# A change to a kernel

A Trainium2 kernel in raw Bass. Each change is traced through the code before it is run; then its result is given, and at the end why.

## The inputs

From the reference program:

~~~python
kernel_name = 'mk_seq_preln_d1_jaxref_r8_62a4be'
~~~

The reference program's inputs, by name, type and shape:

~~~text
L0_attn_hidden_states: float32 [8, 512, 128]
L0_attn_Wq: float32 [128, 1024]
L0_attn_Wk: float32 [128, 1024]
L0_attn_Wv: float32 [128, 1024]
L0_attn_Wo: float32 [1024, 128]
L0_attn_rel_bias: float32 [32, 16]
L0_ffn_keys: float32 [16, 128]
L0_ffn_w1: float32 [16, 512, 128]
L0_ffn_b1: float32 [16, 512]
L0_ffn_w2: float32 [16, 128, 512]
L0_ffn_b2: float32 [16, 128]
L0_ffn_rw: float32 [16, 128]
L0_ffn_rb: float32 [16]
~~~

## The kernel

This version passes the check below. Parts that the changes do not touch are left out, as marked.

~~~python
from contextlib import ExitStack
import concourse.bass as bass
from concourse import mybir
F32 = mybir.dt.float32
F32R = mybir.dt.float32r
BF16 = mybir.dt.bfloat16
U32 = mybir.dt.uint32
I32 = mybir.dt.int32
ALU = mybir.AluOpType
ACT = mybir.ActivationFunctionType
AX = mybir.AxisListType
P = 128
DH = 64
TC = 4
TOP = 4
EPS = 1e-5
BIG = 3.0e38
def layer_kernel(nc, x, wq, wk, wv, wo, rel_bias, onehot, ident, expert_no, before_tok, region, home_row, pad,
                 block_no, upto, seg_row, par_step, experts, b2, keys_t, rw_t, rb, out):
    T, D = x.shape
    S = TC * P
    NB = T // S
    LAST = NB - 1
    NCH = T // P
    H = wq.shape[1] // DH
    NPR = H // 2
    NE = rb.shape[1]
    F = experts.shape[2] * P // (P + D + 1)
    FC = F // P
    NBUCKET = rel_bias.shape[0]
    ROLL = 2 * S
    STRIP = S + (TC - 1) * P
    NEAR = 3 * P
    FAR = (STRIP - NEAR) // 2
    VW = 2 * P
    TILES = 2 * TC
    CHUNKS = NPR * TILES
    VISITS = NPR * TC
    BK = P // TC
    BC = 2
    BLK = BC * P
    REGION = T + BLK
    UN = 8
    NBLK = (T * TOP + NE * (BLK - 1)) // BLK
    NTAB = -(-NBLK // UN) * UN
    REST = (NBLK - 1) // UN
    END = NBLK - REST * UN
    NSEG = 2 * NE
    EARLY = 4 * UN
    assert EARLY <= ((T - S) * TOP - NE * (BLK - 1)) // BLK
    PEEL = 2 * UN
    LAG = 2
    BCH = 512 // BLK
    W2, B1, B2 = F, 2 * F, 2 * F + FC
    EW = B2 + D
    CH_D = TC // 2
    SUM_D, SUM_P = TOP * CH_D, TOP
    YB = 4
    LD_EX = NE * 2 * 16
    LD_R = 11 * 16
    with ExitStack() as ctx:
        def sb(name, shape, dt=F32, stack=ctx):
            return stack.enter_context(nc.sbuf_tensor(name, shape, dt))
        def sem(name):
            return ctx.enter_context(nc.semaphore(name))
        x_all = sb("x_all", [P, NCH, D])
# ... lines 67 to 80 left out
        eno = sb("eno", [P, NE])
        region_sb = sb("region_sb", [P, NE])
        carry = sb("carry", [P, NE])
        home_sb = sb("home_sb", [P, NCH, TOP])
        pad_sb = sb("pad_sb", [P, BC * (D + 1)])
        blkno_sb = sb("blkno_sb", [1, NTAB])
        upto_sb = sb("upto_sb", [1, NE, NE])
        par_at = sb("par_at", [1, NTAB], I32)
# ... lines 89 to 104 left out
        wt = sb("wt", [P, NCH, TOP])
# ... lines 106 to 109 left out
        free = sb("free", [P, TC, NE])
        slotf = sb("slotf", [P, TC, TOP])
        slot = sb("slot", [P, TC * TOP], I32)
        copies = sb("copies", [P, TC, 2, D + 1])
        PROBS = 2 * TC * S
        AHEAD = max(0, NE * EW - (H - 1) * STRIP)
        shared = sb("shared", [P, AHEAD + H * STRIP + PROBS])
# ... lines 117 to 144 left out
        far_sb = late[:, P:P + 2 * H].rearrange("p (a h) -> p a h", a=2)
        roll_dram = nc.dram_tensor("roll_dram", [H, ROLL], F32, kind="Internal").ap()
        pt_dram = nc.dram_tensor("pt_dram", [2, 2, P, TC, TC * 2 * BK], F32, kind="Internal").ap()
        xs_dram = nc.dram_tensor("xs_dram", [NE * REGION + BLK, D + 1], F32, kind="Internal").ap()
        y_dram = nc.dram_tensor("y_dram", [TOP * T, D], F32, kind="Internal").ap()
        y_rows = y_dram.rearrange("(n p k c) d -> n p k c d", p=P, k=TOP, c=TC)
        banks = [ctx.enter_context(nc.psum_tensor(f"bank{n}", [P, 512], F32)) for n in range(8)]
        ps_s, ps_t, ps_a, ps_o = banks[0:4], banks[4:6], banks[6], banks[7]
        ld_x0, ld_x1, ld_x, ld_c, ld_i, ld_w = sem("ld_x0"), sem("ld_x1"), sem("ld_x"), sem("ld_c"), sem("ld_i"), [sem(f"ld_w{n}") for n in "kqv"]
# ... lines 154 to 167 left out
        c_rdy, c_cp, o_rdy, res_rdy = (sem(n) for n in ("c_rdy", "c_cp", "o_rdy", "res_rdy"))
# ... lines 169 to 172 left out
        diff_rdy, idxf_rdy, ev_rdy, es_rdy, ei_rdy, wt_rdy = (sem(n) for n in (
            "diff_rdy", "idxf_rdy", "ev_rdy", "es_rdy", "ei_rdy", "wt_rdy"))
        pick_rdy, mask_rdy, rank_rdy, free_rdy, carry_rdy, sel_rdy, slotf_rdy, slot_rdy = (sem(n) for n in (
            "pick_rdy", "mask_rdy", "rank_rdy", "free_rdy", "carry_rdy", "sel_rdy", "slotf_rdy", "slot_rdy"))
        copy_rdy, sent = sem("copy_rdy"), [sem("sent_even"), sem("sent_odd")]
        ld_ex, tab, at_rdy = sem("ld_ex"), sem("tab"), sem("at_rdy")
        FIRST, OTHERS = slice(0, VW), slice(VW, H * DH)
        def far_strips(a, first, end):
            return strips[:, first:end, a * (FAR + NEAR):a * (FAR + NEAR) + FAR]
        def far_bias(a, first, end):
            return far_sb[:, a, first:end].unsqueeze(2).broadcast_to([P, end - first, FAR])
        def pair_after(b, i, k):
            return divmod(b * NPR + i + k, NPR)
        def before(b, i, k):
            return divmod(b * NPR + i - k, NPR)
        def score_bank(v, hh):
            return ps_s[(2 * v + hh) % 4]
        def route_bank(n):
            return ps_a if n == LAST else ps_t[1]
# ... lines 192 to 196 left out
        def exists(b):
            return b >= 0
        def goes_on(b):
            return b <= LAST
# ... lines 201 to 228 left out
        SCATTERS = TC * TOP
        SENT = SCATTERS // 2 * 16
        def route_pool(pool, n, stage_no):
            if stage_no == "rstd":
                if n:
                    for parity in range(2):
                        pool.wait_ge(sent[parity], n * SENT)
                    pool.nop(nofuse=True)
                pool.wait_ge(ve2, n + 1)
                pool.tensor_tensor(rstd[:, 1], var_eps[:, 1], minus_half[:], ALU.pow).then_inc(rstd2, 1)
            elif stage_no == "copy":
                if n == 0:
                    pool.wait_ge(ld_r, LD_R)
                pool.wait_ge(xn2, (n + 1) * TC)
                pool.nop(nofuse=True)
                pool.tensor_copy(copies[:, :, 1, 0:D], copies[:, :, 0, 0:D]).then_inc(copy_rdy, 1)
                pool.tensor_copy(copies[:, :, :, D], home_sb[:, bass.ds(n * TC, TC), 0:2]).then_inc(copy_rdy, 1)
            else:
                k, c = stage_no // TC, stage_no % TC
                if stage_no == 0:
                    pool.wait_ge(copy_rdy, n * 4 + 2)
                    pool.wait_ge(slot_rdy, n + 1)
                    pool.nop(nofuse=True)
                if k >= 2 and c == 0:
                    pool.wait_ge(sent[k % 2], n * SENT + SENT // 2)
                    pool.nop(nofuse=True)
                    pool.tensor_copy(copies[:, :, k % 2, D:D + 1], home_sb[:, bass.ds(n * TC, TC), k:k + 1])\
                        .then_inc(copy_rdy, 1)
                    pool.wait_ge(copy_rdy, n * 4 + k + 1)
                    pool.nop(nofuse=True)
                pool.indirect_dma_start(xs_dram, bass.IndirectOffsetOnAxis(
                    ap=slot[:, c * TOP + k:c * TOP + k + 1], axis=0), copies[:, c, k % 2, :], None).then_inc(sent[k % 2], 16)
        def moments_of(dve, n, q, stage_no, st, mv, ve):
            if stage_no == 0:
                for c in range(TC):
                    dve.bn_stats(stats[:, q, c, :], x_all[:, bass.ds(n * TC + c, 1), :]).then_inc(st, 1)
            elif stage_no == 1:
                dve.wait_ge(st, (n + 1) * TC)
# ... lines 267 to 339 left out
        ROUTE_STAGES = 17
        def early_table(dve, stage_no):
# ... lines 342 to 364 left out
            elif stage_no == 4:
                dve.wait_ge(tab, 8)
                dve.tensor_scalar(par_at[:, 0:EARLY], eob[:], float(NE - 1), float(EW), ALU.min, ALU.mult).then_inc(at_rdy, 1)
                dve.tensor_tensor(past, past, jump16[:].unsqueeze(1).broadcast_to([1, EARLY, NE]), ALU.mult).then_inc(tab, 1)
            else:
                dve.wait_ge(tab, 9)
                dve.tensor_reduce(hops16[:], past, AX.X, ALU.add).then_inc(tab, 1)
                dve.wait_ge(tab, 10)
                dve.scalar_tensor_tensor(row_at[:, 0:EARLY], blkno_sb[:, 0:EARLY], float(BLK), hops16[:], ALU.mult, ALU.add)\
                    .then_inc(at_rdy, 1)
        EARLY_TABLE = {5: (0, 1), 6: (2, 3), 7: (4, 5)}
        ROUTE_DVE = {2: (0, 1, 2), 3: (3,), 4: (7, 8, 9), 5: (15, 16)}
        ROUTE_DVE_LATE = {3: (4, 5, 6), 4: (13, 14), 5: (10, 11, 12)}
        ROUTE_PE = {3: 0}
        ROUTE_PE_MID = {3: 1, 4: 2}
        ROUTE_ACT = {3: 0, 5: 1}
        ROUTE_POOL = {(2, 2): ("rstd",), (3, 2): ("copy",)}
        SCATTER_AT = [(5, 0), (5, 1)] + [(i, v) for i in (6, 7, 8, 9) for v in range(3)] + [(10, 0), (10, 1)]
        assert len(SCATTER_AT) == SCATTERS and NPR == 8
# ... lines 384 to 395 left out
        def _(sp):
            sp.dma_start(x_all[:, 0:TC, :], x[0:S].rearrange("(n p) d -> p n d", p=P)).then_inc(ld_x0, 16)
            sp.dma_start(onehot_sb, onehot.rearrange("n (a m) -> n a m", a=2)).then_inc(ld_c, 16)
            sp.dma_start(rb_sb[:], rel_bias).then_inc(ld_c, 16)
            sp.dma_start(idn[:], ident).then_inc(ld_i, 16)
            for n, w in enumerate((wk, wq, wv)):
                sp.dma_start(stage[n], w).then_inc(ld_w[n], 16)
            sp.wait_ge(roll_cp, 2)
            sp.dma_start(roll_dram.rearrange("h (a m) -> h a m", a=2), roll_sb).then_inc(roll_st, 16)
            sp.wait_ge(roll_st, 16)
            def load_strips(g):
                sp.dma_start(strips[:, g * TC:(g + 1) * TC, FAR:FAR + NEAR],
                             bass.AP(roll_dram.tensor, g * TC * ROLL + FAR, [[1, P], [ROLL, TC], [1, NEAR]]))\
                    .then_inc(ld_strip[g], 16)
            def load_expert(e):
                sp.dma_start(params[:, e * EW:e * EW + B2], experts[e]).then_inc(ld_ex, 16)
                sp.dma_start(params[:, e * EW + B2:(e + 1) * EW], b2[e:e + 1, :].broadcast_to([P, D])).then_inc(ld_ex, 16)
            load_strips(0)
            sp.dma_start(x_all[:, TC:2 * TC, :], x[S:2 * S].rearrange("(n p) d -> p n d", p=P)).then_inc(ld_x1, 16)
            for to, src in ((keys_sb, keys_t), (rw_sb, rw_t), (lrow, rb.broadcast_to([P, NE])), (eno, expert_no), (before_sb, before_tok),
                            (region_sb, region), (carry, region), (home_sb, home_row.rearrange("p (n k) -> p n k", k=TOP)),
                            (pad_sb, pad), (blkno_sb, block_no),
                            (upto_sb, upto.rearrange("o (a b) -> o a b", a=NSEG)[:, 0:NE, 0:NE])):
                sp.dma_start(to[:], src).then_inc(ld_r, 16)
            load_strips(1)
            sp.dma_start(wo_sb[:], wo.rearrange("(n p) d -> p n d", p=P)).then_inc(ld_wo, 16)
            for g in range(2, H // TC):
                load_strips(g)
            def turn_weights(b, i):
                n = b * NPR + i
                for v in range(2):
                    sp.wait_ge(tr_rdy, 4 * n + 2 * v + 2)
                    if n >= 2:
                        sp.wait_ge(pt_rd[v], 16 * (n - 1))
                    for a in range(TC):
                        sp.dma_start(pt_dram[n % 2, v].rearrange("(k c) a e -> a c k e", k=TC)[a],
                                     turned[a * BK:(a + 1) * BK, v].rearrange("c k j h r -> c k (j h r)")).then_inc(pt_wr[v], 16)
                if n:
                    sp.wait_ge(c_rdy, n)
                for v in range(2):
                    sp.wait_ge(pt_wr[v], 64 * (n + 1))
                    sp.dma_start(pt_d[:, v].rearrange("p a j h r -> p (a j h r)"),
                                 pt_dram[n % 2, v].rearrange("p a e -> p (a e)")).then_inc(pt_rd[v], 16)
            def free_to(b, i):
                return AHEAD if b < LAST else AHEAD + 2 * STRIP * (i + 1)
            loaded = [0]
            def step(b, i):
                turn_weights(b, i)
                n = b * NPR + i + 1
                if 2 <= n < NB:
                    sp.dma_start(x_all[:, n * TC:(n + 1) * TC, :],
                                 x[n * S:(n + 1) * S].rearrange("(n p) d -> p n d", p=P)).then_inc(ld_x, 16)
                if b == LAST:
                    sp.wait_ge(neg_rdy, LAST * CHUNKS + (i + 1) * TILES)
                for _ in range(2 if b == LAST else 1 if b == 1 else 0):
                    if loaded[0] < NE and (loaded[0] + 1) * EW <= free_to(b, i):
                        load_expert(loaded[0])
                        loaded[0] += 1
            run_steps(step, lambda: None)
            assert loaded[0] == NE
        @block.gpsimd
        def _(pool):
            pool.memset(minus_half[:], -0.5).then_inc(half_rdy, 1)
            pool.memset(ones[:], 1.0).then_inc(one_rdy, 1)
            pool.memset(ones_bf[:], 1.0).then_inc(one_rdy, 1)
            pool.wait_ge(half_rdy, 1)
            def rsqrt(n):
                pool.wait_ge(ve_rdy, n + 1)
                pool.tensor_tensor(rstd[:, 0], var_eps[:, 0], minus_half[:], ALU.pow).then_inc(rstd_rdy, 1)
            def normalise_probs(b, i, v):
                pool.wait_ge(rinv_rdy, b * VISITS + i * TC + v + 1)
                pool.nop(nofuse=True)
                for hh in range(2):
                    tile = prob[:, v, hh, :]
                    pool.tensor_scalar(tile, tile, rinv[:, 2 * v + hh:2 * v + hh + 1], 1.0, ALU.mult, ALU.mult)\
                        .then_inc(norm_rdy, 1)
            def step(b, i):
                for v in range(TC):
                    normalise_probs(b, i, v)
                    if b == 0 and i < NPR // 2:
                        a, h = v % 2, H // 2 + 2 * i + v // 2
                        pool.tensor_copy(far_strips(a, h, h + 1), far_bias(a, h, h + 1)).then_inc(far_late, 1)
                    if (i, v) == (0, 3) and b < LAST:
                        rsqrt(b + 1)
                    for n, q in scatters_at(b, i, v):
                        route_pool(pool, n, q)
                    if exists(b - 1):
                        for stage_no in ROUTE_POOL.get((i, v), ()):
                            route_pool(pool, b - 1, stage_no)
            rsqrt(0)
            pool.wait_ge(far_cp, 1)
            run_steps(step, lambda: None)
        @block.scalar
        def _(act):
            def tokens_hi(n):
                act.wait_ge(xt_rdy, n + 1)
                act.activation(xnt_hi[:], ps_t[1][:], ACT.Copy).then_inc(xhi_rdy, 1)
            def keys_hi(b, i, bank):
                act.wait_ge(k_rdy, b * NPR + i + 1)
                act.activation(k_hi[:, i % 2, :], bank[:], ACT.Copy).then_inc(khi_rdy, 1)
# ... lines 496 to 514 left out
            def step(b, i):
                one, two, up = before(b, i, 1), before(b, i, 2), pair_after(b, i, 1)
                if exists(two[0]):
                    context(*two)
                if i == NPR - 1 and b < LAST:
                    tokens_hi(b + 1)
                exps(b, i, 0, 0)
                exps(b, i, 0, 1)
                if exists(one[0]):
                    weights_t(*one, 2, 0)
                if (b, i) == (0, 0):
                    values(0, 0, ps_t[1])
                if goes_on(up[0]):
                    values(*up, ps_a)
                if exists(one[0]):
                    weights_t(*one, 2, 1)
                    weights_t(*one, 3, 0)
                if goes_on(up[0]):
                    queries_hi(*up, ps_a)
                if exists(one[0]):
                    weights_t(*one, 3, 1)
                if goes_on(up[0]):
                    keys_hi(*up, ps_t[0])
                exps(b, i, 1, 0)
                if i in ROUTE_ACT and exists(b - 1):
                    route_act(act, b - 1, ROUTE_ACT[i])
                exps(b, i, 1, 1)
                for v in (2, 3):
                    for hh in range(2):
                        exps(b, i, v, hh)
            def drain():
                context(LAST, NPR - 2)
                for v in (2, 3):
                    for hh in range(2):
                        weights_t(LAST, NPR - 1, v, hh)
                context(LAST, NPR - 1)
            def weights_hi(n, cols):
                act.activation(w_hi[n][:, cols], stage[n][:, cols], ACT.Copy).then_inc(w_hi_rdy, 1)
# ... lines 553 to 609 left out
            def later_turn(b, i):
                return b * NPR + i > 0
# ... lines 612 to 661 left out
            def step(b, i):
                up = pair_after(b, i, 1)
                scores(b, i, 0, 0)
                scores(b, i, 0, 1)
                extras(b, i)
                reciprocal(b, i, 0)
                scores(b, i, 1, 0)
                scores(b, i, 1, 1)
                turn_blocks(b, i, 0)
                if goes_on(up[0]):
                    queries_lo(*up, ps_a)
                    keys_lo(*up, ps_t[0])
                scores(b, i, 2, 0)
                reciprocal(b, i, 1)
                scores(b, i, 2, 1)
                scores(b, i, 3, 0)
                turn_blocks(b, i, 1)
                scores(b, i, 3, 1)
                reciprocal(b, i, 2)
                late_extras(b, i)
                reciprocal(b, i, 3)
            def drain():
                residual(LAST)
# ... lines 685 to 803 left out
            def step(b, i):
                one, two, up = before(b, i, 1), before(b, i, 2), pair_after(b, i, 1)
                n = b * NPR + i
                scores(b, i, 0)
                scores(b, i, 1)
                if exists(one[0]):
                    weights_t(*one, 2, 0)
                if n == 0:
                    pe.wait_ge(w_lo_rdy, 3)
                    project_v(0, ps_t[1])
                if n == 1:
                    pe.wait_ge(w_lo_rdy, 6)
                if n == 2:
                    pe.wait_ge(ld_wo, 16)
                if exists(two[0]):
                    project_out(*two)
                if goes_on(up[0]):
                    if up[0] > b:
                        pe.wait_ge(xlo_rdy, up[0] + 1)
                    project_v(up[1], ps_a)
                if exists(one[0]):
                    weights_t(*one, 2, 1)
                    weights_t(*one, 3, 0)
                if goes_on(up[0]):
                    pe.wait_ge(v_cp, n + 2)
                    project_q(up[1], ps_a)
                if exists(one[0]):
                    weights_t(*one, 3, 1)
                if goes_on(up[0]):
                    if exists(one[0]):
                        pe.wait_ge(pt_cp, 4 * n - 1)
                    project_k(up[1], ps_t[0])
                aside(b, i)
                scores(b, i, 2)
                scores(b, i, 3)
                aside_mid(b, i)
                if exists(one[0]):
                    if goes_on(up[0]):
                        pe.wait_ge(qlo_rdy, n + 2)
                    weigh(*one)
            def drain():
                weights_t(LAST, NPR - 1, 2, 0)
                project_out(LAST, NPR - 2)
                weights_t(LAST, NPR - 1, 2, 1)
                weights_t(LAST, NPR - 1, 3, 0)
                weights_t(LAST, NPR - 1, 3, 1)
                weigh(LAST, NPR - 1)
                project_out(LAST, NPR - 1)
# ... lines 852 to 882 left out
        hops = sb("hops", [1, NTAB - EARLY])
        rowf = sb("rowf", [1, NTAB - EARLY])
        warm = sb("warm", [P, TC])
        xb = sb("xb", [P, UN, BC, D + 1])
        yb = sb("yb", [P, UN, BC, D])
        home = sb("home", [P, UN, BC], I32)
        xbt_hi = sb("xbt_hi", [P, 2, BLK], F32R)
        xbt_lo = sb("xbt_lo", [P, 2, BLK], F32R)
        w1_hi = sb("w1_hi", [P, 2, F], F32R)
        w1_lo = sb("w1_lo", [P, 2, F], F32R)
        act_h = sb("act_h", [P, 2, FC, BLK])
        yk = shared[:, 0:YB * TOP * S].rearrange("p (a k c d) -> p a k c d", k=TOP, c=TC, d=D)
        ps_xt, ps_y, ps_h = banks[0], banks[1], (banks[2:4], banks[4:6])
        def hidden_bank(q, f):
            return ps_h[q % 2][f // BCH][:, f % BCH * BLK:(f % BCH + 1) * BLK]
# ... lines 898 to 902 left out
        hh_rdy, gelu_rdy = sem("hh_rdy"), sem("gelu_rdy")
        y_mm, home_rdy, yb_rdy = sem("y_mm"), sem("home_rdy"), sem("yb_rdy")
        y_sent = [sem(f"y_sent{j}") for j in range(UN)]
        ld_y = [[sem(f"ld_y{a}_{k}") for k in range(TOP)] for a in range(YB)]
        weighed, sum_d, sum_p = sem("weighed"), sem("sum_d"), sem("sum_p")
        st_out = sem("st_out")
        def starts(m, lag):
            return not isinstance(m, int) or m >= lag
        def run_blocks(eng, step, drain, regs=None, table=None, rest=None):
            def keep():
                for j in range(LAG if regs else 0):
                    eng.reg_mov(regs[j], regs[UN + j])
            def load(it):
                for q in range(0, UN if regs else 0, 4):
                    eng.load(regs[LAG + q:LAG + q + 4], table[0:1, bass.ds(it * UN + q, 4)])
            for it in range(PEEL // UN):
                if it:
                    keep()
                load(it)
                for j in range(UN):
                    step(it * UN + j, j)
            for first, end in ((PEEL // UN, EARLY // UN), (EARLY // UN, REST)):
                if first == EARLY // UN and rest:
                    rest()
                with eng.Fori(first, end) as it:
                    keep()
                    load(it)
                    for j in range(UN):
                        step(it * UN + j, j)
            keep()
            load(REST)
            for j in range(END):
                step(REST * UN + j, j)
            drain()
        TAIL_PE = {1: 0, 2: 1, 4: 2}
        TAIL_ACT = {1: 0, 3: 1}
        TAIL_DVE = {2: (4, 5, 6), 3: (7, 8, 9), 4: (10, 11, 13, 14), 5: (12, 15, 16)}
        TAIL_POOL = {m: (2 * m - 4, 2 * m - 3) for m in range(2, 2 + SCATTERS // 2)}
        TAIL_TABLE = {6 + n: n for n in range(8)}
        PADS = 12
        block = ctx.enter_context(nc.Block())
        @block.sync
        def _(sp):
            def load_table():
                sp.dma_start(xs_dram[NE * REGION:NE * REGION + BLK, :].rearrange("(p c) d -> p (c d)", c=BC), pad_sb[:])\
                    .then_inc(ld_pad, 16)
                for to, src in ((upto_all, upto.rearrange("o (a b) -> o a b", a=NSEG)), (seg_sb, seg_row), (step_sb, par_step)):
                    sp.dma_start(to[:], src).then_inc(ld_tab, 16)
            ends_at = [sp.alloc_register(f"end{e}") for e in range(4)]
            rows = [sp.alloc_register(f"row{j}") for j in range(LAG + UN)]
            def fill_up():
                sp.wait_ge(pad_rdy, 1)
                for e in range(NE):
                    if e % 4 == 0:
                        sp.load(ends_at, pad_at[0:1, e:e + 4])
                    end = sp.snap(ends_at[e % 4], min_val=0, max_val=NE * REGION - BLK)
                    sp.dma_start(xs_dram[bass.ds(end, BLK), :].rearrange("(p c) d -> p (c d)", c=BC), pad_sb[:])\
                        .then_inc(pads_sent, 16)
            def step(m, j):
                if isinstance(m, int) and m == UN:
                    load_table()
                if isinstance(m, int) and m == PADS:
                    fill_up()
                if not isinstance(m, int) or m >= UN:
                    sp.wait_ge(xbt_rdy, m - UN + 1)
                    sp.wait_ge(home_rdy, m - UN + 1)
                row = sp.snap(rows[LAG + j], min_val=0, max_val=NE * REGION)
                sp.dma_start(xb[:, j], xs_dram[bass.ds(row, BLK), :].rearrange("(p c) d -> p c d", c=BC)).then_inc(ld_xb[j], 16)
            def rest():
                sp.wait_ge(at_rdy, 4)
                sp.wait_ge(ld_pad, 16)
                for parity in range(2):
                    sp.wait_ge(sent[parity], NB * SENT)
                sp.wait_ge(pads_sent, NE * 16)
            sp.wait_ge(at_rdy, 2)
            for parity in range(2):
                sp.wait_ge(sent[parity], LAST * SENT)
            run_blocks(sp, step, lambda: None, rows, row_at, rest)
            for j in range(UN):
                sp.wait_ge(y_sent[j], BC * 16 * (REST + (1 if j < END else 0)))
            def fetch(n):
                for k in range(TOP):
                    sp.dma_start(yk[:, n % YB, k], y_rows[n, :, k]).then_inc(ld_y[n % YB][k], 16)
            for n in range(YB):
                fetch(n)
            for n in range(NB):
                sp.wait_ge(sum_d, (n + 1) * SUM_D)
                sp.wait_ge(sum_p, (n + 1) * SUM_P)
                sp.dma_start(out[n * S:(n + 1) * S, :].rearrange("(n p) d -> p n d", p=P),
                             x_all[:, n * TC:(n + 1) * TC, :]).then_inc(st_out, 16)
                if n + YB < NB:
                    fetch(n + YB)
            sp.wait_ge(st_out, 16 * NB)
        @block.gpsimd
        def _(pool):
            route_pool(pool, LAST, "rstd")
            route_pool(pool, LAST, "copy")
            def step(m, j):
                pool.wait_ge(home_rdy, m + 1)
                pool.wait_ge(yb_rdy, m + 1)
                pool.nop(nofuse=True)
                for c in range(BC):
                    pool.indirect_dma_start(y_dram, bass.IndirectOffsetOnAxis(ap=home[:, j, c:c + 1], axis=0), yb[:, j, c, :],
                                            None, bounds_check=TOP * T - 1, oob_is_err=False).then_inc(y_sent[j], 16)
                if isinstance(m, int):
                    for q in TAIL_POOL.get(m, ()):
                        route_pool(pool, LAST, q)
            run_blocks(pool, step, lambda: None)
            for n in range(NB):
                here = x_all[:, n * TC + CH_D:(n + 1) * TC, :]
                for k in range(TOP):
                    pool.wait_ge(weighed, (n * TOP + k + 1) * (TC - CH_D))
                    if k:
                        pool.wait_ge(sum_p, n * SUM_P + k)
                    pool.tensor_tensor(here, here, yk[:, n % YB, k, CH_D:TC, :], ALU.add).then_inc(sum_p, 1)
        @block.scalar
        def _(act):
            act.activation(warm[:], minus_half[:], ACT.Gelu)
            act.wait_ge(at_rdy, 2)
            act.wait_ge(ld_ex, LD_EX)
            at = [act.alloc_register(f"a_at{j}") for j in range(LAG + UN)]
            def turned_hi(m, q):
                act.wait_ge(xbt_rdy, m + 1)
                act.activation(xbt_hi[:, q % 2, :], ps_xt[:, 0:BLK], ACT.Copy).then_inc(xbhi_rdy, 1)
            def weights_hi(m, q):
                w = act.snap(at[LAG + q], min_val=0, max_val=(NE - 1) * EW)
                act.activation(w1_hi[:, q % 2, :], params[:, bass.ds(w, F)], ACT.Copy).then_inc(w1hi_rdy, 1)
            def gelu(m, q):
                w = act.snap(at[LAG + q], min_val=0, max_val=(NE - 1) * EW)
                for f in range(FC):
                    if f % BCH == 0:
                        act.wait_ge(hh_rdy, m * (FC // BCH) + f // BCH + 1)
                    act.activation(act_h[:, q % 2, f, :], hidden_bank(q, f), ACT.Gelu,
                                   bias=params[:, bass.ds(w + (B1 + f), 1)]).then_inc(gelu_rdy, 1)
            def step(m, j):
                turned_hi(m, j)
                weights_hi(m, j)
                if isinstance(m, int) and m in TAIL_ACT:
                    route_act(act, LAST, TAIL_ACT[m])
                if starts(m, 1):
                    gelu(m - 1, j - 1)
            def drain():
                gelu(NBLK - 1, END - 1)
            run_blocks(act, step, drain, at, par_at, lambda: act.wait_ge(at_rdy, 4))
            for n in range(NB):
                for k in range(TOP):
                    act.wait_ge(ld_y[n % YB][k], 16 * (n // YB + 1))
                    for c in range(CH_D, TC):
                        rows = yk[:, n % YB, k, c, :]
                        act.activation(rows, rows, ACT.Copy, scale=wt[:, n * TC + c, k:k + 1]).then_inc(weighed, 1)
        @block.vector
        def _(dve):
            def table(stage_no):
                new = slice(NE, NSEG)
                if stage_no == 0:
                    dve.tensor_copy(pad_at[:], carry[0:1, :]).then_inc(pad_rdy, 1)
                    dve.scalar_tensor_tensor(fill[:], carry[0:1, :], float(BLK - 1), region_sb[0:1, :], ALU.add, ALU.subtract)\
                        .then_inc(tab2, 1)
                    dve.wait_ge(tab2, 1)
                    dve.tensor_scalar(nblk_i[:], fill[:], BLK.bit_length() - 1, None, ALU.logical_shift_right).then_inc(tab2, 1)
                    dve.wait_ge(tab2, 2)
                    dve.tensor_copy(nall[:], nblk_i[:]).then_inc(tab2, 1)
# ... lines 1065 to 1115 left out
            def finish(m, q):
                j = q % UN
                w = dve.snap(at[LAG + q], min_val=0, max_val=(NE - 1) * EW)
                dve.wait_ge(ld_xb[j], 16 * ((m - j) // UN + 1) if isinstance(m, int) else (m - j) * (16 // UN) + 16)
                dve.tensor_copy(home[:, j, :], xb[:, j, :, D]).then_inc(home_rdy, 1)
                dve.wait_ge(y_mm, m + 1)
                dve.tensor_tensor(yb[:, j], ps_y[:, 0:BC * D].rearrange("p (c d) -> p c d", d=D),
                                  params[:, bass.ds(w + B2, D)].unsqueeze(1).broadcast_to([P, BC, D]), ALU.add)\
                    .then_inc(yb_rdy, 1)
            def step(m, j):
                if not isinstance(m, int) or m >= UN:
                    dve.wait_ge(y_sent[j], (m - j) * (BC * 16 // UN))
                turned_lo(m, j)
                weights_lo(m, j)
                if isinstance(m, int):
                    for stage_no in TAIL_DVE.get(m, ()):
                        route_dve(dve, LAST, stage_no)
                    if m in TAIL_TABLE:
                        table(TAIL_TABLE[m])
                if starts(m, LAG):
                    finish(m - LAG, j - LAG)
            def drain():
                finish(NBLK - 2, END - 2)
                finish(NBLK - 1, END - 1)
            dve.wait_ge(at_rdy, 2)
            dve.wait_ge(ld_ex, LD_EX)
            run_blocks(dve, step, drain, at, par_at, lambda: dve.wait_ge(at_rdy, 4))
            for n in range(NB):
                for k in range(TOP):
                    dve.wait_ge(ld_y[n % YB][k], 16 * (n // YB + 1))
                    for c in range(CH_D):
                        if k:
                            dve.wait_ge(sum_d, n * SUM_D + (k - 1) * CH_D + c + 1)
                        here = x_all[:, n * TC + c, :]
                        dve.scalar_tensor_tensor(here, yk[:, n % YB, k, c, :], wt[:, n * TC + c, k:k + 1], here,
                                                 ALU.mult, ALU.add).then_inc(sum_d, 1)
        @block.tensor
        def _(pe):
            pe.wait_ge(ld_ex, LD_EX)
            pe.wait_ge(at_rdy, 2)
            at = [pe.alloc_register(f"p_at{j}") for j in range(LAG + UN)]
            def turn(m, q):
                j = q % UN
                if not isinstance(m, int) or m >= 1:
                    pe.wait_ge(xblo_rdy, m)
                pe.wait_ge(ld_xb[j], 16 * (m // UN + 1) if isinstance(m, int) else (m - j) * (16 // UN) + 16)
                for c in range(BC):
                    mm = pe.transpose(ps_xt[:, c * P:(c + 1) * P], xb[:, j, c, 0:D], idn[:])
                mm.then_inc(xbt_rdy, 1)
            def hidden(m, q):
                if not isinstance(m, int) or m >= 2:
                    pe.wait_ge(gelu_rdy, m * FC - FC)
                pe.wait_ge(xblo_rdy, m + 1)
                pe.wait_ge(w1lo_rdy, m + 1)
                hi, lo = xbt_hi[:, q % 2, :], xbt_lo[:, q % 2, :]
                for f in range(FC):
                    to, units = hidden_bank(q, f), slice(f * P, (f + 1) * P)
                    pe.matmul(to, w1_lo[:, q % 2, units], hi, start=True, stop=False)
                    pe.matmul(to, w1_hi[:, q % 2, units], lo, start=False, stop=False)
                    mm = pe.matmul(to, w1_hi[:, q % 2, units], hi, start=False, stop=True)
                    if f % BCH == BCH - 1:
                        mm.then_inc(hh_rdy, 1)
            def second(m, q):
                w = pe.snap(at[LAG + q], min_val=0, max_val=(NE - 1) * EW)
                if not isinstance(m, int) or m >= 1:
                    pe.wait_ge(yb_rdy, m)
                pe.wait_ge(gelu_rdy, m * FC + FC)
                for c in range(BC):
                    for f in range(FC):
                        mm = pe.matmul(ps_y[:, c * D:(c + 1) * D], act_h[:, q % 2, f, c * P:(c + 1) * P],
                                       params[:, bass.ds(w + (W2 + f * D), D)], start=(f == 0), stop=(f == FC - 1))
                mm.then_inc(y_mm, 1)
            def step(m, j):
                turn(m, j)
                if isinstance(m, int) and m in TAIL_PE:
                    if TAIL_PE[m] == 2:
                        pe.wait_ge(lg_rdy, NB)
                    route_pe(pe, LAST, TAIL_PE[m])
                if starts(m, 1):
                    hidden(m - 1, j - 1)
                if starts(m, LAG):
                    second(m - LAG, j - LAG)
            def drain():
                hidden(NBLK - 1, END - 1)
                second(NBLK - 2, END - 2)
                second(NBLK - 1, END - 1)
            run_blocks(pe, step, drain, at, par_at, lambda: pe.wait_ge(at_rdy, 4))
_INS = ["x", "wq", "wk", "wv", "wo", "rel_bias", "onehot", "ident", "expert_no", "before_tok", "region", "home_row", "pad",
         "block_no", "upto", "seg_row", "par_step", "experts", "b2", "keys_t", "rw_t", "rb"]
def kernel(**inputs):
# ... lines 1206 to 1211 left out
    B, S, D = hs.shape
    NBUCKET, H = a["L0_attn_rel_bias"].shape
    E, F, _ = a["L0_ffn_w1"].shape
# ... lines 1215 to 1220 left out
                   * f32(half - exact)).astype(np.int32)
    bucket = np.where(off > 0, half, 0) + np.where(dist < exact, dist, np.minimum(far, half - 1))
    onehot = (np.arange(NBUCKET)[:, None] == bucket[None, :]).astype(f32)
    batch, chunk = np.divmod(np.arange(B * S // 128), 4)
    home_row = (((batch[:, None] * 128 + np.arange(128)[:, None, None]) * 4 + np.arange(4)) * 4 + chunk[:, None])
    home_row = home_row.astype(f32).reshape(128, -1)
    pad = np.zeros((128, 2, D + 1), f32)
    pad[:, :, D] = 4 * B * S
    arrays = {
        "x": hs.reshape(B * S, D),
        "wq": a["L0_attn_Wq"], "wk": a["L0_attn_Wk"], "wv": a["L0_attn_Wv"], "wo": a["L0_attn_Wo"],
        "rel_bias": a["L0_attn_rel_bias"], "onehot": onehot, "ident": np.eye(128, dtype=f32),
        "expert_no": np.tile(np.arange(E, dtype=f32), (128, 1)),
        "before_tok": np.triu(np.ones((128, 128), f32), 1), "region": np.tile(np.arange(E, dtype=f32) * (B * S + 256), (128, 1)),
        "home_row": home_row, "pad": pad.reshape(128, -1), "block_no": np.arange(B * S * 4 // 256 + E, dtype=f32)[None],
        "upto": np.tril(np.ones((2 * E, 2 * E), f32)).reshape(1, -1),
        "seg_row": np.append(np.tile(np.arange(E, dtype=f32), 2), f32(E))[None] * (B * S + 256),
        "par_step": np.tile(np.append(np.ones(E - 1, f32), f32(1 - E)), 2)[None] * (F * 2 * D // 128 + F // 128 + D),
# ... lines 1239 to 1247 left out
    args = [nc.dram_tensor(f"in_{k}", arrays[k].shape, mybir.dt.from_np(arrays[k].dtype), kind="ExternalInput").ap()
            for k in _INS]
    res = nc.dram_tensor("out_0", (B * S, D), F32, kind="ExternalOutput").ap()
# ... lines 1251 to 1254 left out
~~~

## The check

Each version is built for the chip and then run in the instruction-level simulator with its race detector on. The run must end, and the outputs must be finite and agree with the reference within bounds. A version can fail by a data race, a semaphore race, a deadlock, NaN or inf, wrong values, a read of memory that it has not written, or a refusal by the build. The simulator fills memory that was never written with NaN and refuses most reads of bytes that still belong to an earlier tile. The race detector takes semaphore waits and drains, with what follows from them, as order. Queue order serves between TensorE's matmuls and transposes, except in the row-tile case below; on another engine it does not order a compute instruction's write after an earlier compute instruction's read, whatever the distance. It also counts as data races, when nothing orders them, two engines on one PSUM bank and 32-partition quadrant, reads included; two matmuls from different row tiles of one tiling mode into one bank and quadrant; and two Pool instructions in which different Q7 cores both read or both write the same 16 partitions, the cores being counted from each operand's start partition. A wait on an engine's compute instruction covers its earlier compute instructions. Most reads of SBUF or PSUM bytes last written under another tensor's name are refused, padding included.

## Change 1, to the kernel above

~~~diff
--- before.py
+++ after.py
@@ -53,9 +53,7 @@
     BCH = 512 // BLK
     W2, B1, B2 = F, 2 * F, 2 * F + FC
     EW = B2 + D
-    CH_D = TC // 2
-    SUM_D, SUM_P = TOP * CH_D, TOP
-    YB = 4
+    RW = D + 2
     LD_EX = NE * 2 * 16
     LD_R = 11 * 16
     with ExitStack() as ctx:
@@ -81,8 +79,8 @@
         eno = sb("eno", [P, NE])
         region_sb = sb("region_sb", [P, NE])
         carry = sb("carry", [P, NE])
-        home_sb = sb("home_sb", [P, NCH, TOP])
-        pad_sb = sb("pad_sb", [P, BC * (D + 1)])
+        home_sb = sb("home_sb", [P, NCH])
+        pad_sb = sb("pad_sb", [P, BC * RW])
         blkno_sb = sb("blkno_sb", [1, NTAB])
         upto_sb = sb("upto_sb", [1, NE, NE])
         par_at = sb("par_at", [1, NTAB], I32)
@@ -110,7 +108,7 @@
         free = sb("free", [P, TC, NE])
         slotf = sb("slotf", [P, TC, TOP])
         slot = sb("slot", [P, TC * TOP], I32)
-        copies = sb("copies", [P, TC, 2, D + 1])
+        copies = sb("copies", [P, TC, 2, RW])
         PROBS = 2 * TC * S
         AHEAD = max(0, NE * EW - (H - 1) * STRIP)
         shared = sb("shared", [P, AHEAD + H * STRIP + PROBS])
@@ -145,9 +143,10 @@
         far_sb = late[:, P:P + 2 * H].rearrange("p (a h) -> p a h", a=2)
         roll_dram = nc.dram_tensor("roll_dram", [H, ROLL], F32, kind="Internal").ap()
         pt_dram = nc.dram_tensor("pt_dram", [2, 2, P, TC, TC * 2 * BK], F32, kind="Internal").ap()
-        xs_dram = nc.dram_tensor("xs_dram", [NE * REGION + BLK, D + 1], F32, kind="Internal").ap()
-        y_dram = nc.dram_tensor("y_dram", [TOP * T, D], F32, kind="Internal").ap()
-        y_rows = y_dram.rearrange("(n p k c) d -> n p k c d", p=P, k=TOP, c=TC)
+        xs_dram = nc.dram_tensor("xs_dram", [NE * REGION + BLK, RW], F32, kind="Internal").ap()
+        y_odd = nc.dram_tensor("y_odd", [T, D], F32, kind="Internal").ap()
+        y_sum = [out, y_odd]
+        zeros = shared[:, 0:T * D // P // 2]
         banks = [ctx.enter_context(nc.psum_tensor(f"bank{n}", [P, 512], F32)) for n in range(8)]
         ps_s, ps_t, ps_a, ps_o = banks[0:4], banks[4:6], banks[6], banks[7]
         ld_x0, ld_x1, ld_x, ld_c, ld_i, ld_w = sem("ld_x0"), sem("ld_x1"), sem("ld_x"), sem("ld_c"), sem("ld_i"), [sem(f"ld_w{n}") for n in "kqv"]
@@ -175,12 +174,17 @@
         pick_rdy, mask_rdy, rank_rdy, free_rdy, carry_rdy, sel_rdy, slotf_rdy, slot_rdy = (sem(n) for n in (
             "pick_rdy", "mask_rdy", "rank_rdy", "free_rdy", "carry_rdy", "sel_rdy", "slotf_rdy", "slot_rdy"))
         copy_rdy, sent = sem("copy_rdy"), [sem("sent_even"), sem("sent_odd")]
+        zero_rdy, y_init = sem("zero_rdy"), [sem("y_init_even"), sem("y_init_odd")]
         ld_ex, tab, at_rdy = sem("ld_ex"), sem("tab"), sem("at_rdy")
         FIRST, OTHERS = slice(0, VW), slice(VW, H * DH)
         def far_strips(a, first, end):
             return strips[:, first:end, a * (FAR + NEAR):a * (FAR + NEAR) + FAR]
         def far_bias(a, first, end):
             return far_sb[:, a, first:end].unsqueeze(2).broadcast_to([P, end - first, FAR])
+        def store_tokens(sp, n):
+            sp.wait_ge(res_rdy, n + 1)
+            sp.dma_start(out[n * S:(n + 1) * S, :].rearrange("(n p) d -> p n d", p=P),
+                         x_all[:, n * TC:(n + 1) * TC, :]).then_inc(y_init[0], 16)
         def pair_after(b, i, k):
             return divmod(b * NPR + i + k, NPR)
         def before(b, i, k):
@@ -242,19 +246,20 @@
                 pool.wait_ge(xn2, (n + 1) * TC)
                 pool.nop(nofuse=True)
                 pool.tensor_copy(copies[:, :, 1, 0:D], copies[:, :, 0, 0:D]).then_inc(copy_rdy, 1)
-                pool.tensor_copy(copies[:, :, :, D], home_sb[:, bass.ds(n * TC, TC), 0:2]).then_inc(copy_rdy, 1)
+                pool.tensor_copy(copies[:, :, :, D], home_sb[:, bass.ds(n * TC, TC)].unsqueeze(2).broadcast_to([P, TC, 2]))\
+                    .then_inc(copy_rdy, 1)
             else:
                 k, c = stage_no // TC, stage_no % TC
                 if stage_no == 0:
-                    pool.wait_ge(copy_rdy, n * 4 + 2)
+                    pool.wait_ge(wt_rdy, n + 1)
                     pool.wait_ge(slot_rdy, n + 1)
                     pool.nop(nofuse=True)
-                if k >= 2 and c == 0:
-                    pool.wait_ge(sent[k % 2], n * SENT + SENT // 2)
-                    pool.nop(nofuse=True)
-                    pool.tensor_copy(copies[:, :, k % 2, D:D + 1], home_sb[:, bass.ds(n * TC, TC), k:k + 1])\
-                        .then_inc(copy_rdy, 1)
-                    pool.wait_ge(copy_rdy, n * 4 + k + 1)
+                if c == 0:
+                    if k >= 2:
+                        pool.wait_ge(sent[k % 2], n * SENT + SENT // 2)
+                        pool.nop(nofuse=True)
+                    pool.tensor_copy(copies[:, :, k % 2, D + 1:RW], wt[:, bass.ds(n * TC, TC), k:k + 1]).then_inc(copy_rdy, 1)
+                    pool.wait_ge(copy_rdy, n * 6 + k + 3)
                     pool.nop(nofuse=True)
                 pool.indirect_dma_start(xs_dram, bass.IndirectOffsetOnAxis(
                     ap=slot[:, c * TOP + k:c * TOP + k + 1], axis=0), copies[:, c, k % 2, :], None).then_inc(sent[k % 2], 16)
@@ -374,10 +379,10 @@
                     .then_inc(at_rdy, 1)
         EARLY_TABLE = {5: (0, 1), 6: (2, 3), 7: (4, 5)}
         ROUTE_DVE = {2: (0, 1, 2), 3: (3,), 4: (7, 8, 9), 5: (15, 16)}
-        ROUTE_DVE_LATE = {3: (4, 5, 6), 4: (13, 14), 5: (10, 11, 12)}
+        ROUTE_DVE_LATE = {3: (4, 5, 6), 4: (13, 14, 10, 11, 12)}
         ROUTE_PE = {3: 0}
         ROUTE_PE_MID = {3: 1, 4: 2}
-        ROUTE_ACT = {3: 0, 5: 1}
+        ROUTE_ACT = {3: 0, 4: 1}
         ROUTE_POOL = {(2, 2): ("rstd",), (3, 2): ("copy",)}
         SCATTER_AT = [(5, 0), (5, 1)] + [(i, v) for i in (6, 7, 8, 9) for v in range(3)] + [(10, 0), (10, 1)]
         assert len(SCATTER_AT) == SCATTERS and NPR == 8
@@ -413,7 +418,7 @@
             load_strips(0)
             sp.dma_start(x_all[:, TC:2 * TC, :], x[S:2 * S].rearrange("(n p) d -> p n d", p=P)).then_inc(ld_x1, 16)
             for to, src in ((keys_sb, keys_t), (rw_sb, rw_t), (lrow, rb.broadcast_to([P, NE])), (eno, expert_no), (before_sb, before_tok),
-                            (region_sb, region), (carry, region), (home_sb, home_row.rearrange("p (n k) -> p n k", k=TOP)),
+                            (region_sb, region), (carry, region), (home_sb, home_row),
                             (pad_sb, pad), (blkno_sb, block_no),
                             (upto_sb, upto.rearrange("o (a b) -> o a b", a=NSEG)[:, 0:NE, 0:NE])):
                 sp.dma_start(to[:], src).then_inc(ld_r, 16)
@@ -441,6 +446,14 @@
             loaded = [0]
             def step(b, i):
                 turn_weights(b, i)
+                if (b, i) == (0, NPR - 2):
+                    sp.wait_ge(zero_rdy, 1)
+                    for a in range(2):
+                        sp.dma_start(y_odd.rearrange("(a p r) d -> a p (r d)", a=2, p=P)[a], zeros).then_inc(y_init[1], 16)
+                if (b, i) == (1, 0):
+                    sp.wait_ge(y_init[1], 32)
+                if i == 2 and exists(b - 1):
+                    store_tokens(sp, b - 1)
                 n = b * NPR + i + 1
                 if 2 <= n < NB:
                     sp.dma_start(x_all[:, n * TC:(n + 1) * TC, :],
@@ -458,6 +471,7 @@
             pool.memset(minus_half[:], -0.5).then_inc(half_rdy, 1)
             pool.memset(ones[:], 1.0).then_inc(one_rdy, 1)
             pool.memset(ones_bf[:], 1.0).then_inc(one_rdy, 1)
+            pool.memset(zeros, 0.0).then_inc(zero_rdy, 1)
             pool.wait_ge(half_rdy, 1)
             def rsqrt(n):
                 pool.wait_ge(ve_rdy, n + 1)
@@ -883,7 +897,8 @@
         hops = sb("hops", [1, NTAB - EARLY])
         rowf = sb("rowf", [1, NTAB - EARLY])
         warm = sb("warm", [P, TC])
-        xb = sb("xb", [P, UN, BC, D + 1])
+        xb = sb("xb", [P, UN, BC, RW])
+        ysum = sb("ysum", [P, BC, D])
         yb = sb("yb", [P, UN, BC, D])
         home = sb("home", [P, UN, BC], I32)
         xbt_hi = sb("xbt_hi", [P, 2, BLK], F32R)
@@ -891,7 +906,6 @@
         w1_hi = sb("w1_hi", [P, 2, F], F32R)
         w1_lo = sb("w1_lo", [P, 2, F], F32R)
         act_h = sb("act_h", [P, 2, FC, BLK])
-        yk = shared[:, 0:YB * TOP * S].rearrange("p (a k c d) -> p a k c d", k=TOP, c=TC, d=D)
         ps_xt, ps_y, ps_h = banks[0], banks[1], (banks[2:4], banks[4:6])
         def hidden_bank(q, f):
             return ps_h[q % 2][f // BCH][:, f % BCH * BLK:(f % BCH + 1) * BLK]
@@ -903,9 +917,7 @@
         hh_rdy, gelu_rdy = sem("hh_rdy"), sem("gelu_rdy")
         y_mm, home_rdy, yb_rdy = sem("y_mm"), sem("home_rdy"), sem("yb_rdy")
         y_sent = [sem(f"y_sent{j}") for j in range(UN)]
-        ld_y = [[sem(f"ld_y{a}_{k}") for k in range(TOP)] for a in range(YB)]
-        weighed, sum_d, sum_p = sem("weighed"), sem("sum_d"), sem("sum_p")
-        st_out = sem("st_out")
+        ysum_rdy, st_out = sem("ysum_rdy"), sem("st_out")
         def starts(m, lag):
             return not isinstance(m, int) or m >= lag
         def run_blocks(eng, step, drain, regs=None, table=None, rest=None):
@@ -965,7 +977,7 @@
                     fill_up()
                 if not isinstance(m, int) or m >= UN:
                     sp.wait_ge(xbt_rdy, m - UN + 1)
-                    sp.wait_ge(home_rdy, m - UN + 1)
+                    sp.wait_ge(yb_rdy, (m - UN) * BC + BC)
                 row = sp.snap(rows[LAG + j], min_val=0, max_val=NE * REGION)
                 sp.dma_start(xb[:, j], xs_dram[bass.ds(row, BLK), :].rearrange("(p c) d -> p c d", c=BC)).then_inc(ld_xb[j], 16)
             def rest():
@@ -974,47 +986,38 @@
                 for parity in range(2):
                     sp.wait_ge(sent[parity], NB * SENT)
                 sp.wait_ge(pads_sent, NE * 16)
+            store_tokens(sp, LAST)
             sp.wait_ge(at_rdy, 2)
             for parity in range(2):
                 sp.wait_ge(sent[parity], LAST * SENT)
             run_blocks(sp, step, lambda: None, rows, row_at, rest)
-            for j in range(UN):
-                sp.wait_ge(y_sent[j], BC * 16 * (REST + (1 if j < END else 0)))
-            def fetch(n):
-                for k in range(TOP):
-                    sp.dma_start(yk[:, n % YB, k], y_rows[n, :, k]).then_inc(ld_y[n % YB][k], 16)
-            for n in range(YB):
-                fetch(n)
-            for n in range(NB):
-                sp.wait_ge(sum_d, (n + 1) * SUM_D)
-                sp.wait_ge(sum_p, (n + 1) * SUM_P)
-                sp.dma_start(out[n * S:(n + 1) * S, :].rearrange("(n p) d -> p n d", p=P),
-                             x_all[:, n * TC:(n + 1) * TC, :]).then_inc(st_out, 16)
-                if n + YB < NB:
-                    fetch(n + YB)
-            sp.wait_ge(st_out, 16 * NB)
         @block.gpsimd
         def _(pool):
             route_pool(pool, LAST, "rstd")
             route_pool(pool, LAST, "copy")
             def step(m, j):
                 pool.wait_ge(home_rdy, m + 1)
-                pool.wait_ge(yb_rdy, m + 1)
+                pool.wait_ge(yb_rdy, m * BC + BC)
+                if not isinstance(m, int):
+                    pool.wait_ge(y_sent[(j - 2) % UN], (m - j) * (BC * 16 // UN) + (BC * 16 if j >= 2 else 0))
+                elif m >= 2:
+                    pool.wait_ge(y_sent[(j - 2) % UN], ((m - 2) // UN + 1) * BC * 16)
                 pool.nop(nofuse=True)
                 for c in range(BC):
-                    pool.indirect_dma_start(y_dram, bass.IndirectOffsetOnAxis(ap=home[:, j, c:c + 1], axis=0), yb[:, j, c, :],
-                                            None, bounds_check=TOP * T - 1, oob_is_err=False).then_inc(y_sent[j], 16)
+                    pool.indirect_dma_start(y_sum[j % 2], bass.IndirectOffsetOnAxis(ap=home[:, j, c:c + 1], axis=0), yb[:, j, c, :],
+                                            None, bounds_check=T - 1, oob_is_err=False, compute_op=ALU.add).then_inc(y_sent[j], 16)
                 if isinstance(m, int):
                     for q in TAIL_POOL.get(m, ()):
                         route_pool(pool, LAST, q)
+            pool.wait_ge(y_init[0], 16 * NB)
+            pool.wait_ge(y_init[1], 32)
             run_blocks(pool, step, lambda: None)
-            for n in range(NB):
-                here = x_all[:, n * TC + CH_D:(n + 1) * TC, :]
-                for k in range(TOP):
-                    pool.wait_ge(weighed, (n * TOP + k + 1) * (TC - CH_D))
-                    if k:
-                        pool.wait_ge(sum_p, n * SUM_P + k)
-                    pool.tensor_tensor(here, here, yk[:, n % YB, k, CH_D:TC, :], ALU.add).then_inc(sum_p, 1)
+            for j in range(UN):
+                pool.wait_ge(y_sent[j], BC * 16 * (REST + (1 if j < END else 0)))
+            pool.nop(nofuse=True)
+            pool.dma_start(out.rearrange("(p r) d -> p (r d)", r=TC * TC), y_odd.rearrange("(p r) d -> p (r d)", r=TC * TC),
+                           accum_op=ALU.add, max_dma_last_dim=4096).then_inc(st_out, 16)
+            pool.wait_ge(st_out, 16)
         @block.scalar
         def _(act):
             act.activation(warm[:], minus_half[:], ACT.Gelu)
@@ -1044,12 +1047,6 @@
             def drain():
                 gelu(NBLK - 1, END - 1)
             run_blocks(act, step, drain, at, par_at, lambda: act.wait_ge(at_rdy, 4))
-            for n in range(NB):
-                for k in range(TOP):
-                    act.wait_ge(ld_y[n % YB][k], 16 * (n // YB + 1))
-                    for c in range(CH_D, TC):
-                        rows = yk[:, n % YB, k, c, :]
-                        act.activation(rows, rows, ACT.Copy, scale=wt[:, n * TC + c, k:k + 1]).then_inc(weighed, 1)
         @block.vector
         def _(dve):
             def table(stage_no):
@@ -1118,10 +1115,16 @@
                 w = dve.snap(at[LAG + q], min_val=0, max_val=(NE - 1) * EW)
                 dve.wait_ge(ld_xb[j], 16 * ((m - j) // UN + 1) if isinstance(m, int) else (m - j) * (16 // UN) + 16)
                 dve.tensor_copy(home[:, j, :], xb[:, j, :, D]).then_inc(home_rdy, 1)
+                if not isinstance(m, int) or m >= 1:
+                    dve.wait_ge(yb_rdy, m * BC)
+                    dve.nop(nofuse=True)
                 dve.wait_ge(y_mm, m + 1)
-                dve.tensor_tensor(yb[:, j], ps_y[:, 0:BC * D].rearrange("p (c d) -> p c d", d=D),
+                dve.tensor_tensor(ysum[:], ps_y[:, 0:BC * D].rearrange("p (c d) -> p c d", d=D),
                                   params[:, bass.ds(w + B2, D)].unsqueeze(1).broadcast_to([P, BC, D]), ALU.add)\
-                    .then_inc(yb_rdy, 1)
+                    .then_inc(ysum_rdy, 1)
+                dve.wait_ge(ysum_rdy, m + 1)
+                for c in range(BC):
+                    dve.tensor_scalar(yb[:, j, c, :], ysum[:, c, :], xb[:, j, c, D + 1:RW], None, ALU.mult).then_inc(yb_rdy, 1)
             def step(m, j):
                 if not isinstance(m, int) or m >= UN:
                     dve.wait_ge(y_sent[j], (m - j) * (BC * 16 // UN))
@@ -1140,15 +1143,6 @@
             dve.wait_ge(at_rdy, 2)
             dve.wait_ge(ld_ex, LD_EX)
             run_blocks(dve, step, drain, at, par_at, lambda: dve.wait_ge(at_rdy, 4))
-            for n in range(NB):
-                for k in range(TOP):
-                    dve.wait_ge(ld_y[n % YB][k], 16 * (n // YB + 1))
-                    for c in range(CH_D):
-                        if k:
-                            dve.wait_ge(sum_d, n * SUM_D + (k - 1) * CH_D + c + 1)
-                        here = x_all[:, n * TC + c, :]
-                        dve.scalar_tensor_tensor(here, yk[:, n % YB, k, c, :], wt[:, n * TC + c, k:k + 1], here,
-                                                 ALU.mult, ALU.add).then_inc(sum_d, 1)
         @block.tensor
         def _(pe):
             pe.wait_ge(ld_ex, LD_EX)
@@ -1178,7 +1172,7 @@
             def second(m, q):
                 w = pe.snap(at[LAG + q], min_val=0, max_val=(NE - 1) * EW)
                 if not isinstance(m, int) or m >= 1:
-                    pe.wait_ge(yb_rdy, m)
+                    pe.wait_ge(ysum_rdy, m)
                 pe.wait_ge(gelu_rdy, m * FC + FC)
                 for c in range(BC):
                     for f in range(FC):
@@ -1221,11 +1215,9 @@
                    * f32(half - exact)).astype(np.int32)
     bucket = np.where(off > 0, half, 0) + np.where(dist < exact, dist, np.minimum(far, half - 1))
     onehot = (np.arange(NBUCKET)[:, None] == bucket[None, :]).astype(f32)
-    batch, chunk = np.divmod(np.arange(B * S // 128), 4)
-    home_row = (((batch[:, None] * 128 + np.arange(128)[:, None, None]) * 4 + np.arange(4)) * 4 + chunk[:, None])
-    home_row = home_row.astype(f32).reshape(128, -1)
-    pad = np.zeros((128, 2, D + 1), f32)
-    pad[:, :, D] = 4 * B * S
+    home_row = np.arange(B * S).reshape(-1, 128).T.astype(f32)
+    pad = np.zeros((128, 2, D + 2), f32)
+    pad[:, :, D] = B * S
     arrays = {
         "x": hs.reshape(B * S, D),
         "wq": a["L0_attn_Wq"], "wk": a["L0_attn_Wk"], "wv": a["L0_attn_Wv"], "wo": a["L0_attn_Wo"],
~~~

### Trace

1. The diff in order.
   - Constants: `CH_D`, `SUM_*` and `YB` go; `RW = D + 2` comes in.
   - `home_sb` shrinks to [P, NCH]; `pad_sb`, `copies`, `xs_dram` and `xb` rows widen to RW.
   - `y_dram` is replaced by `y_sum = [out, y_odd]`; `zeros` is a view of `shared`.
   - New semaphores are `zero_rdy`, `y_init[0/1]` and `ysum_rdy`; `store_tokens` is new.
   - `route_pool` puts the weight in column D+1, with six `copy_rdy` increments per batch.
   - Route stages 10, 11, 12 and ACT stage 1 move from i=5 to i=4.
   - SP zeroes `y_odd`, stores tokens, and reloads `xb` on `yb_rdy`.
   - Pool memsets `zeros`, scatters with add, and ends with an accumulating DMA.
   - DVE `finish` goes through `ysum`; PE `second` waits on `ysum_rdy`. The combining loops go.
   - Host `home_row` and `pad` change.

2. Sizes. The transpose puts D on the bank's partitions and D=128 fits. The host's NTAB is 4T/256+E, and EARLY=32 rules out T=2048. T=4096, NE=16, F=512 agrees with everything printed: EW=1024+4+128=1156, STRIP=896, AHEAD=18496-13440=5056, NBLK=(16384+4080)//256=79, NTAB=80, REST=9, END=7. These numbers are inferred. `(14336-4080)//256`=40 satisfies the EARLY assertion.

3. Row layout. `np.arange(B*S).reshape(-1,128).T` puts n*128+p at [p, n], matching `x` as "(n p) d -> p n d". The copy into `copies[:, :, :, D]` is [P,4,2] from a broadcast [P,4,2]. Pad rows are (128, 2, 130), with id T in column D and weight 0 in column D+1. `pad_sb` holds 2*130 values, and each `xs_dram` block is read as p, c, 130. The shapes agree.

4. `copy_rdy` counts. Batch n: the "copy" stage adds 2, then each k adds 1, so 6 per batch. Waits for n=0 are 3, 4, 5, 6; for n=7 they are 45 to 48. Does the weight write hit a scatter still reading? For k=0,1 the "rstd" stage waited `sent[parity] >= n*128`. For k=2,3 the wait is n*128+64, four DMAs of 16, which is exactly the earlier k of that parity. The dropped `copy_rdy` wait at stage 0 is covered by n*6+3, since the semaphore cannot reach 3 without the first two copies.

5. Weights moved earlier. Can ACT stage 1 at i=4 wait on something DVE does only later? The tail gives a bound: `TAIL_ACT` runs stage 1 at m=3, while DVE runs (7,8,9) at m=3 and 10 only at m=4 after `turned_lo(4)`, which needs ACT to have gone on. So the input comes from stage 9 or earlier. In step 4, DVE runs 7,8,9 in `extras`, before ACT's later exps are required. Stages 10,11,12 then run in the late slot, ahead of the Pool scatter at (5,0). The tail's stage 12 and slot stage 16 sit in the same DVE step 5, so Pool's `wt_rdy` wait adds no cycle. The bodies of `route_dve` and `route_act` are left out, including the number of `wt_rdy` increments.

6. `store_tokens`. It waits `res_rdy >= n+1` at SP step (n+1, 2). `project_out` of the last pair is issued by PE at (n+1, 1). DVE then performs the residual; since routing stage 0 starts at i=2, it must come by then. `residual` is left out; its result is TC*D=512 columns, one bank, so a single increment is plausible. With the combine removed, no printed line writes `x_all[n]` afterwards, so the store's read has no later writer. LAST is stored at the head of the second block, after DVE's drain.

7. `zeros`. Width is 4096*128/128/2 = 2048 floats of `shared`, below AHEAD=5056. `y_odd` as (a p r) d gives two halves of [128, 2048], covering all of it. SP waits `zero_rdy`, issues both, and waits `y_init[1] >= 32` at (1,0), before the first `load_expert` in that same step overwrites columns 0:1156. That hazard is closed by the added wait. Strips start after AHEAD according to `free_to`. Whether `stage` or `onehot_sb` also lies in columns 0:2048 during batch 0 is decided by left-out allocation lines, and the memset has no wait before it. This remains unseen.

8. Accumulate order, the central risk. The Trainium skill's DMA page warns that an accumulate reads and later writes its destination with nothing holding the bytes, and that repeated indices in one DMA lose additions. Inside one block all rows belong to one expert, and a token picks an expert once, so c=0 and c=1 name disjoint rows. Pads carry T and exceed `bounds_check=T - 1`. Between blocks: m=2 waits `y_sent[0] >= 32`; m=8 waits `y_sent[6] >= 32`; m=9 waits `y_sent[7] >= 32`. In the loop at it=5: j=0 waits `y_sent[6] >= 40*4=160`, which is five rounds (it 0..4); j=3 waits `y_sent[1] >= 192`, six rounds. Last, m=78: (76//8+1)*32=320 on slot 4. Blocks of one parity are a full chain, and the other parity writes another tensor, since UN is even. All counts are complete totals, so a partial DMA increment cannot satisfy them.

9. Initial values before the adds: Pool waits `y_init[0] >= 128` and `y_init[1] >= 32` before `run_blocks`. SP issues the last store before anything in its second block that depends on Pool, so there is no cycle.

10. `finish`. For m=0: `home` is copied, `ysum` written (`ysum_rdy` 1), waited for, then two `yb` writes (`yb_rdy` 2). For m=1: the wait `yb_rdy >= 2` closes the overwrite of `ysum`, and `ysum_rdy >= 2` closes the read. For m=78 the values are 156 and 79. PE's next `second` waits `ysum_rdy >= m`, and `ysum` is the only reader of `ps_y`. The scalar `xb[:, j, c, D + 1:RW]` is a [P,1] fp32 SBUF operand, legal on VectorE. SP's reload at m=8 waits `yb_rdy >= 2`, after both scalar reads and the earlier `home` copy of block 0. `yb` and `home` reuse stays behind DVE's own `y_sent[j]` wait at step m.

11. Final add. Pool waits 320 on slots 0..6 and 288 on slot 7, matching REST + (j<END). The DMA is fp32 on both sides and is issued from GpSimd, as accumulation requires of the issuing engine. Each row is 16*128=2048 elements, at the inline unit's stated maximum of 2048; the outer dimension is 256, and destinations do not repeat. `st_out >= 16` finishes it. SP's removed waits have these as replacements, and `weighed`, `sum_d`, `sum_p` leave with both waiters and incrementers.

12. Space: second-phase growth is 16 + 256 floats, about 1 KiB, beside a first phase that shrinks slightly. No total can be formed, and the growth is small.

13. Weighing. No printed line yields a fault. The riskiest new access is the read-modify-write of `out` by consecutive same-parity blocks, closed by `pool.wait_ge(y_sent[(j - 2) % UN], ...)`. The residual doubt is the unwaited memset of `zeros` against hidden users of `shared`, which would show as a data race. The forecast is a pass.

Verdict before the run: it passes the check (chance of passing: 77 in 100).

### Result

The version passed the check. It also gave the right result on a Trainium2 chip.

## Why change 1 passed

A near version failed with a data race:

~~~text
RaceCondition: Single-core race (core 0)
WRITE(ysum) without proper synchronization with prior op READ(ysum) which is DVE instruction #2127, but this WRITE is only synchronized with DVE instructions through #2126.
Prior Instruction I-18143 : DVE TensorScalarPtr wait:S[ysum_rdy]>=6 out=[dt.float32@yb_set+1280:[[2048, 128], [1, 128]]] in=[dt.float32@ysum_set:[[256, 128], [1, 128]], dt.float32@xb_set+1429:[[2080, 128], [1, 1]]] op0=AluOpType.mult reverse0=False op1=AluOpType.bypass reverse1=False apply_transpose=False is_tensor_scalar_addr=False is_scalar_tensor_tensor=False is_tensor_tensor_scan=False negate_second_output=False  update:S[yb_rdy]++1
[cut]
~~~

From that version to this one:

~~~diff
--- before.py
+++ after.py
@@ -1116,4 +1116,7 @@
                 dve.wait_ge(ld_xb[j], 16 * ((m - j) // UN + 1) if isinstance(m, int) else (m - j) * (16 // UN) + 16)
                 dve.tensor_copy(home[:, j, :], xb[:, j, :, D]).then_inc(home_rdy, 1)
+                if not isinstance(m, int) or m >= 1:
+                    dve.wait_ge(yb_rdy, m * BC)
+                    dve.nop(nofuse=True)
                 dve.wait_ge(y_mm, m + 1)
                 dve.tensor_tensor(ysum[:], ps_y[:, 0:BC * D].rearrange("p (c d) -> p c d", d=D),
~~~

The most fragile spot is `ysum`, a single buffer that VectorE rewrites for every block. In `finish`, the two `tensor_scalar` calls of one block read it and the next block's `tensor_tensor` overwrites it. The check statement gives the rule: on an engine other than TensorE, queue order does not order a write after an earlier read. `dve.wait_ge(yb_rdy, m * BC)` supplies that order, because each of the BC = 2 reads per block increments `yb_rdy`.

The near version lacks this wait and its `nop`. Its prior instruction carries `wait:S[ysum_rdy]>=6`, so m = 5. The output `yb_set+1280` is 5*256, and `xb_set+1429` is 5*260+129: slot 5, c = 0. The offending WRITE is likely block 6's.

The write is synchronized only through #2126, while the read is #2127. The likely reason is that `pe.wait_ge(ysum_rdy, m)` and then `y_mm` carry order back to VectorE only up to the previous `ysum` write, not the reads after it. With the wait, block 6 needs `yb_rdy` at 12, which includes both reads of block 5.

The adds into `out` and `y_odd` hold through the `y_sent[(j - 2) % UN]` waits between blocks of one parity. The near version was not run on a chip.

The trace in hindsight. Step 10 decided it: it named `yb_rdy >= 2` at m=1 as closing the overwrite of `ysum`, the very line the near version lacks. Step 13 ranked the accumulation chain riskier, and step 8's counts for that chain hold on recount: 32, 160, 192 and 320. The inferred D=128 in step 2 is confirmed by the message's strides, 2080 = 8*2*130 and 2048 = 8*2*128. Step 5 on the route stages and `wt_rdy`, step 6 on `residual`, and step 7 on hidden users of `shared` rested on left-out lines. The pass settles all three for the checked run, and the chip's result was right as well.

To carry over. When a change puts a single scratch buffer between a VectorE write and later VectorE reads in a per-block loop, look for a wait on the readers' semaphore before the next write. A wait chained through the writer's semaphore does not cover those reads.
